# A change to a kernel

A Trainium2 kernel in raw Bass. Each change is traced through the code before it is run; then its result is given, and at the end why.

## The inputs

From the reference program:

~~~python
kernel_name = 'mk_gnn_preln_d2_gnn_r8_89a80f'
~~~

The reference program's inputs, by name, type and shape:

~~~text
x: float32 [6250, 64]
src: int32 [206250]
dst: int32 [206250]
edge_attr_64: float32 [206250, 64]
edge_weight: float32 [206250]
L0_gnn_W1: float32 [128, 64]
L0_gnn_b1: float32 [64]
L0_gnn_W2: float32 [64, 64]
L0_gnn_b2: float32 [64]
L0_gnn_U1: float32 [128, 64]
L0_gnn_c1: float32 [64]
L0_gnn_U2: float32 [64, 64]
L0_gnn_c2: float32 [64]
~~~

## The kernel

This version passes the check below. Parts that the changes do not touch are left out, as marked.

~~~python
from contextlib import ExitStack
import concourse.bass as bass
from concourse import mybir
ALU = mybir.AluOpType
ACT = mybir.ActivationFunctionType
F32 = mybir.dt.float32
I32 = mybir.dt.int32
BF16 = mybir.dt.bfloat16
F16 = mybir.dt.float16
AX_X = mybir.AxisListType.X
ds = bass.ds
P = 128
D = 64
T = 8
GE = P * T
W = 40
RING = 3
TWO = 2
NP = 125
BLK = 5
CN = NP * BLK
# ... lines 22 to 27 left out
SLACK = 31.0
WB = 112
STAGE = 4
QUAD = 4
LATE = 2
BACK = 6
SPLIT = 3
PIECES = 10
SLOTS = 4
ALONE = 6
def steps(eng, count, unroll, body):
    assert count % unroll == 0
# ... lines 40 to 44 left out
def piped(eng, count, unroll, stages, between=None, alone=None):
    assert count % unroll == 0
# ... lines 47 to 68 left out
def in_turns(eng, count, unroll, stages, alone):
    longest = max(lag for lag, _ in stages)
    whole = count // unroll
    assert alone % unroll == 0 and alone >= longest
# ... lines 73 to 86 left out
def wait_count(eng, sem, n):
    if n > 0:
        eng.wait_ge(sem, n)
def build(nc, x, src, dst, edge_attr, edge_weight, w1, b1, w2, b2, u1, c1, u2, c2, out):
# ... lines 91 to 93 left out
    CHUNKS = NB // BLK
    FULL = E // GE
    GROUPS = FULL + 1
    OVERLAP = FULL * GE - (E - GE)
    HALF = (GROUPS // 2 + 1, GROUPS // 2 - 1)
    BATCHES = GROUPS // 2
    TILES = GROUPS * T
    COLS = 2 * T * WT
    GC = T * WT
    ROW = NB * GC
    KEYS = NB * WT
    PARAMETERS = 9
    BADS = 2 * T + 6
    WINDOWS = -(-N // W)
    assert GROUPS % 2 == 0 and HALF[0] % 2 == 0 and max(HALF) <= P and KEYS <= 512
    assert N == NB * NP and NB == CHUNKS * BLK and CHUNKS % 2 == 0 and FULL % RING == 0
    per_group = N * GE / E
    SUMMED = [min(GROUPS, -int(-(CN * (c + 1) + SLACK) // per_group) + 1) for c in range(CHUNKS)]
    READY = [SUMMED[c] + 6 for c in range(CHUNKS)]
    QUADS = GROUPS // QUAD
    GAP = 4
    def ready_for(b):
        first = b // 2 * 2 if b // 2 < QUADS else b
        return sum(READY[c] <= 2 * first + 2 for c in range(CHUNKS - 1))
    waiting = [(c, q) for c in range(CHUNKS - 1) for q in range(QUADS) if c >= ready_for(2 * q)]
    LATE_AT, LATE_STEP, LATE_FRONT = {}, [], []
    late_of = [[] for _ in range(QUADS)]
    def updating(s):
        return any(SUMMED[c] <= s < SUMMED[c] + GAP for c in range(CHUNKS))
    for s in range(GROUPS):
        LATE_AT[s] = []
        if updating(s):
# ... lines 126 to 132 stand in the diff
                break
            waiting.pop(0)
            n = len(LATE_STEP)
            assert not late_of[q] or LATE_STEP[late_of[q][-1]] + 3 <= s
            LATE_FRONT.append(late_of[q][-1] if late_of[q] else None)
            late_of[q].append(n)
            LATE_STEP.append(s)
            LATE_AT[s].append((n, c, q))
    LATE_QUAD = [q for s in range(GROUPS) for _, _, q in LATE_AT[s]]
    def late_place(s, i):
        return max(i - 1, 0) if len(LATE_AT[s]) == 3 else i
    def late_by(s):
        return sum(at < s for at in LATE_STEP)
    def multiplied(b):
        return ready_for(b) + (len(late_of[b // 2]) if b // 2 < QUADS else 0)
    def direct_upto(b):
        return sum(ready_for(i) > 0 for i in range(b + 1))
    ENDS = QUADS + 1
    def groups_of(q):
        return min(QUAD, GROUPS - QUAD * q)
    def batches_of(q):
        return [b for b in (2 * q, 2 * q + 1) if 0 <= b < BATCHES]
    def chunks_left(q):
        return range(multiplied(2 * q), CHUNKS)
    FIRST_PIECE = [sum(len(chunks_left(i)) for i in range(q)) for q in range(ENDS + 1)]
    def has_body(g):
        return ready_for(g // 2) < CHUNKS - 1
    STEP = int(per_group)
    def window(b):
        return 2 * STEP * (b - 1)
    SHIFT = WB - 2 * STEP
    LAST_BATCH = [max(b for b in range(BATCHES) if b == 0 or window(b) < CN * (c + 1)) for c in range(CHUNKS)]
    assert all(window(b) + WB <= N + W for b in range(BATCHES))
    table1 = nc.dram_tensor("table1", (N, D), F32, kind="Internal").ap()
    table2 = nc.dram_tensor("table2", (N, D), F32, kind="Internal").ap()
    adjacency = nc.dram_tensor("adjacency", (GROUPS, P, ROW), F32, kind="Internal").ap()
    partial = nc.dram_tensor("partial", (P, BATCHES * COLS), F32, kind="Internal").ap()
# ... lines 170 to 176 stand in the diff
        def psum(name, shape):
            return ctx.enter_context(nc.psum_tensor(name, shape, F32))
        def sem(name):
            return ctx.enter_context(nc.semaphore(name))
        x_all = sb("x_all", [NP, NB * D])
        h2 = sb("h2", [NP, NB * D])
        cent = h2[:, :]
        row_all = h2[:, :]
        row_sum = sb("row_sum", [NP, NB])
        mean = sb("mean", [NP, NB])
        var = sb("var", [NP, NB])
        std = sb("std", [NP, NB])
        rstd = sb("rstd", [NP, NB])
        sq = sb("sq", [NP, 2, BC])
        nodes = sb("nodes", [P, 2 * N + W])
        hT = nodes[0:D + 1, 0:N]
        acc1 = nodes[0:D + 1, N:]
        sums1 = nodes[:, N:]
        beside = nodes[0:DEG + 1, 0:N]
        acc2 = nodes[0:D, 0:N + W]
        t_all = sb("t_stage", [P, 2, CN])
        t_stage = t_all[0:D + 1, :, :]
        stage = sb("stage", [P, max(STAGE * ROW, 10 * GE)])
        tiles = stage[:, 0:STAGE * ROW].rearrange("p (s h c) -> p s h c", s=STAGE, h=NB)
        early = stage[:, 0:10 * GE].rearrange("g (k h e) -> g k h e", k=5, h=2)
        wgt_g = early[:, 0]
# ... lines 203 to 227 left out
        node_off = sb("node_off", [P, BATCHES])
# ... lines 229 to 233 left out
        rings = sb("rings", [P, 3 * TWO * T * D + TWO * T * (D + 1)])
        eaT = rings[:, 0:TWO * T * D].rearrange("p (s a e) -> p s a e", s=TWO, e=P)
        pre = rings[:, TWO * T * D:2 * TWO * T * D].rearrange("p (s t f) -> p s t f", s=TWO, f=D)
        lo_g = rings[:, 0:2 * GE].rearrange("g (h e) -> g h e", h=2)
        ea_ring = rings[:, 2 * TWO * T * D:3 * TWO * T * D].rearrange("p (s f) -> p s f", s=TWO)
        hid = rings[:, 3 * TWO * T * D:].rearrange("p (s t f) -> p s t f", s=TWO, f=D + 1)
        rows = sb("rows", [P, RING, T, D])
        hot = sb("hot", [P, TWO, T, W])
        h_stage = hot[0:NP, :, :, :].rearrange("p s t w -> p (s t w)").rearrange("p (s f) -> p s f", s=2)
        hot_sum = sb("hot_sum", [P, TWO, W])
# ... lines 244 to 248 left out
        assert 2 * GROUPS * T <= 2 * (QW + PARTS * QW + KW) and PIECES * 4 * BLK * GC <= STAGE * ROW
# ... lines 250 to 263 left out
        assert STAGE * ROW + 2 * COLS + 2 * QCOLS <= 10 * GE
# ... lines 265 to 270 left out
        assert len(late_sum) == BACK
# ... lines 272 to 288 left out
        ea_bank = pair[0][:, 0, :]
        q_bank = pair[0][:, 1, :]
# ... lines 291 to 361 left out
        ea_loaded = [sem(f"ea_loaded{s}") for s in range(TWO)]
        ea_turned = sem("ea_turned")
        eaT_kept = sem("eaT_kept")
        q_made = sem("q_made")
        pre_made = sem("pre_made")
# ... lines 367 to 380 left out
        late_back = [sem(f"late_back{s}") for s in range(BACK)]
        late_stored = [sem(f"late_stored{s}") for s in range(BACK)]
        late_done = sem("late_done")
        late_kept = sem("late_kept")
# ... lines 385 to 388 left out
        x1_made = sem("x1_made")
# ... lines 390 to 434 left out
        def back_loads(n):
            return sum(LATE_FRONT[i] is not None or ready_for(2 * LATE_QUAD[i]) > 0
                       for i in range(n % BACK, n + 1, BACK))
# ... lines 438 to 444 left out
        def load_groups(eng, tile, dram, loaded):
            split = (HALF[0] - 1) * GE
            for h, g0, n, start in ((0, 1, HALF[0] - 1, 0), (1, 0, HALF[1], split)):
                many = n // 16 * 16
                of = dram[start:start + n * GE].rearrange("(g e) -> g e", e=GE)
                eng.dma_start(tile[g0:g0 + many, h, :], of[0:many, :]).then_inc(loaded, 16)
                eng.dma_start(tile[g0 + many:g0 + n, h, :], of[many:n, :]).then_inc(loaded, 16)
# ... lines 452 to 454 left out
        def _(sp):
# ... lines 456 to 461 left out
            for to, of in ((w1b2[0:D, 0:D], w1[D:2 * D, :]),
# ... lines 463 to 467 left out
                sp.dma_start(to, of).then_inc(par_loaded, 16)
            def load_ea(g, slot):
                wait_step(sp, ea_turned, g - TWO)
# ... lines 471 to 480 left out
            def store_adjacency(g):
                skip, last = ready_for(g // 2) * CW, (CHUNKS - 1) * CW
# ... lines 483 to 494 left out
            def load_late(n, c, q, fresh):
# ... lines 496 to 503 left out
                if front is not None:
                    sp.wait_ge(late_stored[front % BACK], 16 * (front // BACK + 1))
                elif ready_for(2 * q):
# ... lines 507 to 509 left out
                if front is not None or ready_for(2 * q):
                    if n >= BACK:
                        sp.wait_ge(late_stored[n % BACK], 16 * (n // BACK))
                    sp.dma_start(late_sum[n % BACK], sums_of(2 * q, 2)).then_inc(late_back[n % BACK], 16)
            def store_late(n, q):
                sp.wait_ge(late_kept, n + 1)
                sp.dma_start(sums_of(2 * q, 2), late_sum[n % BACK]).then_inc(late_stored[n % BACK], 16)
            def load_partial(q):
                wait_count(sp, u_kept, q - SLOTS + 1)
                n = len(batches_of(q))
                sp.dma_start(s_back[:, q % SLOTS, 0:n * COLS], sums_of(2 * q, n)).then_inc(s_loaded[q % SLOTS], 16)
            def load_piece(q, n, c):
                slot, many = n % PIECES, groups_of(q)
                wait_count(sp, piece_used, n - PIECES + 1)
                to = piece[:, slot, 0:many * CW]
                if c == CHUNKS - 1:
                    sp.dma_start(to, tail[q, :, 0:many * CW]).then_inc(piece_loaded[slot], 16)
                else:
                    sp.dma_start(to.rearrange("p (g w) -> p g w", g=many),
                                 adjacency[QUAD * q:QUAD * q + many, :, c * CW:(c + 1) * CW].rearrange("g p w -> p g w")
                                 ).then_inc(piece_loaded[slot], 16)
            def store_out(c, slot):
                store_rows(sp, c, slot)
            def fast_groups():
                for g in range(SLOTS):
                    load_ea(g, g % TWO)
                for s in range(GROUPS + 4):
                    if 1 <= s <= GROUPS:
                        store_adjacency(s - 1)
                    if s % 2 == 0 and s >= 4:
# ... lines 540 to 546 stand in the diff
                    for n, c, q in LATE_AT.get(s + 1, []):
                        load_late(n, c, q, q not in LATE_QUAD[:n])
            def fast_end():
                sp.wait_ge(direct_kept, direct_upto(BATCHES - 1))
                for s in range(STAGE):
                    sp.wait_ge(adj_stored[s], 16 * sum(has_body(g) for g in range(s, GROUPS, STAGE)))
                    sp.wait_ge(tail_stored[s], 16 * len(range(s, GROUPS, STAGE)))
# ... lines 554 to 562 stand in the diff
            def store_t2(c, slot):
                wait_step(sp, h2_staged, c)
                sp.dma_start(blocks(table2, c), by_block(chunked(row_all, c))).then_inc(t2_stored[slot], 16)
            sp.wait_ge(fast_made, 2)
            fast = sp.value_load(fast_i[0:1, 0:1], min_val=0, max_val=1)
            with sp.If(fast > 0):
                fast_groups()
                fast_end()
            with sp.Else():
                steps(sp, GROUPS, TWO, load_ea)
                steps(sp, CHUNKS, 2, store_t2)
                for s in range(2):
                    sp.wait_ge(t2_stored[s], 16 * CHUNKS // 2)
                steps(sp, CHUNKS, 2, store_out)
            for s in range(2):
                sp.wait_ge(t1_stored[s], 16 * CHUNKS // 2)
                sp.wait_ge(out_stored[s], 16 * CHUNKS // 2)
        @block.gpsimd
        def _(pool):
            pool.memset(eps[:, :], 1e-5).then_inc(consts_set, 1)
            pool.memset(ones[:, :], 1.0).then_inc(consts_set, 1)
            pool.memset(ident[:, :], 0.0).then_inc(pool_step, 1)
            pool.memset(w1b2[:, :], 0.0).then_inc(pool_step, 1)
            pool.memset(u1_deg[:, :], 0.0).then_inc(pool_step, 1)
            pool.wait_ge(pool_step, 3)
            pool.affine_select(out=ident[:, :], in_=ident[:, :], compare_op=ALU.not_equal, fill=1.0, base=0,
                               pattern=[[-1, P]], channel_multiplier=1).then_inc(consts_set, 1)
# ... lines 590 to 643 left out
            def gather1(g):
                if g >= RING:
                    pool.wait_ge(pre_made, g - RING + 1)
# ... lines 647 to 659 left out
            pool.wait_ge(pre_made, GROUPS)
# ... lines 661 to 670 left out
        def _(act):
            def square(n):
                def body(c, slot):
                    wait_step(act, ln_cent, c + (n - 1) * CHUNKS)
                    act.activation(sq[:, slot, :], chunked(cent, c), ACT.Square).then_inc(ln_sq, 1)
                return body
            def root(n):
                def body(c, slot):
                    wait_step(act, ln_var, c + (n - 1) * CHUNKS)
                    act.activation(of_chunk(std, c), of_chunk(var, c), ACT.Sqrt, bias=eps[0:NP, :],
                                   scale=1.0 / D).then_inc(ln_std, 1)
                return body
# ... lines 683 to 704 left out
            unrolled(CHUNKS, ((1, root(1)), (0, square(1)), (2, stage_hT), (3, stage_t1), (3, clear_first)), 10,
# ... lines 706 to 722 left out
            def keep_eaT(g, slot, bank):
                wait_step(act, ea_turned, g)
                wait_step(act, q_made, g - TWO)
                act.copy(eaT[:, slot, :, :].rearrange("p a e -> p (a e)"), bank).then_inc(eaT_kept, 1)
            def make_hid(g, slot):
                wait_step(act, pre_made, g)
                wait_step(act, group_done, g - TWO)
                act.activation(hid[:, slot, :, 0:D], pre[:, slot, :, :], ACT.Relu).then_inc(hid_made, 1)
            def keep_tile(g, t):
                i = g * T + t
                if t == 0 and g >= STAGE:
                    wait_count(act, adj_stored[g % STAGE], 16 * sum(has_body(i) for i in range(g % STAGE, g, STAGE)))
                    act.wait_ge(tail_stored[g % STAGE], 16 * (g // STAGE))
                    wait_count(act, direct_done, direct_upto((g - STAGE) // 2))
                act.wait_ge(tile_built, i + 1)
                act.copy(tiles[:, g % STAGE, :, t * WT:(t + 1) * WT],
                         build_bank[i % 3][:, 0:KEYS].rearrange("p (h w) -> p h w", w=WT)).then_inc(tile_kept, 1)
            def keep_partial(b):
                n = direct_upto(b)
                act.wait_ge(direct_done, n)
                if n > 2:
                    act.wait_ge(s_stored[n % 2], 16 * ((n - 1) // 2))
                act.copy(s_stage[:, n % 2, :], u_bank).then_inc(direct_kept, 1)
            def relu_g(c, half):
                cols = (0, SPLIT * NP) if half == 0 else (SPLIT * NP, CN)
                act.wait_ge(g_made, 2 * c + half + 1)
                wait_count(act, up_made, c)
                act.activation(t_stage[0:D, 0, cols[0]:cols[1]], mid_bank[0:D, 0:cols[1] - cols[0]],
                               ACT.Relu).then_inc(g_staged, 1)
            def clear_sums(c):
                last = N + W if c == CHUNKS - 1 else (c + 1) * CN
                act.wait_ge(g_made, 2 * c + 2)
                act.activation(acc2[:, c * CN:last], ones[0:D, 0:1].to_broadcast([D, last - c * CN]), ACT.Copy,
                               scale=0.0).then_inc(acc2_cleared, 1)
            def fast_groups():
# ... lines 758 to 777 stand in the diff
                            relu_g(c, 1)
                        if s == SUMMED[c] + 2:
                            clear_sums(c)
                        if s == SUMMED[c] + 3:
# ... lines 782 to 787 stand in the diff
                wait_count(act, f_made, 2 * (q - 1))
                act.copy(u_turn[:, q % 2, 0:n], turn_bank[q % 2][:, 0:n]).then_inc(u_turn_kept, 1)
            def fast_end():
                chunk = 0
                for q in range(ENDS):
                    keep_turned(q)
                    if q >= LAST_BATCH[chunk] // 2 + 4:
                        store_rows(act, chunk, chunk % 2)
                        chunk += 1
                for c in range(chunk, CHUNKS):
                    store_rows(act, c, c % 2)
            def stage_g(c, slot):
                wait_step(act, g_made, c)
                wait_step(act, up_made, c - 2)
                act.activation(t_stage[0:D, slot, :].rearrange("f (b n) -> f b n", n=NP),
                               wide(slot)[:, :, 0:NP], ACT.Relu).then_inc(g_staged, 1)
            def stage_a(c, slot):
                wait_step(act, a_turned, c - 2)
                act.copy(t_stage[0:D, slot, :], acc2[:, ds(c * CN, CN)]).then_inc(a_staged, 1)
            def slow_eaT(g, slot):
                keep_eaT(g, slot, pair[slot][:, 0, :])
            act.wait_ge(fast_made, 2)
            fast = act.value_load(fast_i[0:1, 0:1], min_val=0, max_val=1)
            with act.If(fast > 0):
                fast_groups()
                fast_end()
            with act.Else():
                act.wait_ge(table_turned, 20)
                act.wait_ge(kept_dve, 8)
                in_turns(act, GROUPS, TWO, ((2, make_hid), (0, slow_eaT)), ALONE)
                piped(act, CHUNKS, 2, ((0, stage_g), (2, root(2)), (1, square(2))))
# ... lines 819 to 824 left out
        def _(pe):
# ... lines 826 to 828 left out
            def turn_half(j):
                h, q = j // 2 % 2, j % 2
                n = HALF[h]
                of = (src_f, lo_g, wgt_g, key_g, rel_g)[j // 4]
                for t in range(4 * q, 4 * q + 4):
                    last = pe.transpose(pair[3][:, j % 2, (t % 4) * P:(t % 4) * P + n],
                                        of[0:n, h, t * P:(t + 1) * P], ident[0:n, 0:n])
# ... lines 836 to 903 left out
            def turn_ea(g, slot, bank):
                pe.wait_ge(ea_loaded[slot], g // TWO * 16 + 16) if isinstance(g, int) else \
                    pe.wait_ge(ea_loaded[slot], (g - slot) // TWO * 16 + 16)
                for a in range(T // 2):
                    last = pe.transpose(bank[:, a * P:(a + 1) * P],
                                        ea_ring[:, slot, a * P:(a + 1) * P], ident[:, :])
                last.then_inc(ea_turned, 1)
            def make_q(g, slot, bank):
                wait_step(pe, eaT_kept, g)
                for a in range(T // 2):
                    last = pe.matmul(bank[:, a * P:(a + 1) * P], eaT[:, slot, a, :], w1b2[:, :],
                                     start=True, stop=True)
                last.then_inc(q_made, 1)
# ... lines 917 to 921 left out
            def sum_hid(g, slot):
                wait_step(pe, hot_made, g)
                wait_step(pe, hid_made, g)
                wait_step(pe, acc_added, g - 1)
                for t in range(T):
                    pe.matmul(half_of(sum_bank, t)[:, 0:W], hid[:, slot, t, 0:D], hot[:, slot, t, :],
                              start=(t < 2), stop=(t >= T - 2))
                wait_step(pe, hot_summed, g)
                pe.matmul(sum_bank[D:P, W:2 * W], ones[:, 0:D], hot_sum[:, slot, :], start=True,
                          stop=True).then_inc(group_done, 1)
            def build_tile(g, t):
                i = g * T + t
                q, u = i // 4, i % 4
                if u == 0:
                    pe.wait_ge(quad_made, q + 1)
                wait_count(pe, tile_kept, i - 2)
                for k in range(PARTS):
                    last = pe.matmul(build_bank[i % 3][:, 0:KEYS], hot_w[q % 2][k][:, :, u], hot_key[q % 2][:, u, :],
                                     start=(k == 0), stop=(k == PARTS - 1))
                last.then_inc(tile_built, 1)
            def direct(b, half):
                many = ready_for(b) * BLK
                low, high = (0, many // 2) if half == 0 else (many // 2, many)
                if half == 0:
                    pe.wait_ge(tile_kept, (2 * b + 2) * T)
                    pe.wait_ge(h2_staged, ready_for(b))
                    wait_count(pe, direct_kept, direct_upto(b) - 1)
                slot = 2 * b % STAGE
                for h in range(low, high):
                    last = pe.matmul(half_of(u_bank, h), h2[:, h * D:(h + 1) * D], tiles[0:NP, slot:slot + 2, h, :],
                                     start=(h < 2), stop=(h >= many - 2))
                if half == 1:
                    last.then_inc(direct_done, 1)
            def late_products(s, first, upto):
                for i in range(first, upto):
                    n, c, q = LATE_AT[s][i]
                    if i == first:
                        wait_count(pe, late_kept, n)
                        wait_count(pe, x1_made, sum(SUMMED[k] < s for k in range(CHUNKS)))
                    pe.wait_ge(h2_staged, c + 1)
                    pe.wait_ge(late_loaded[n % LATE], 16 * (n // LATE + 1))
                    held = late_piece[0:NP, n % LATE, :].rearrange("p (g h c) -> p g h c", g=QUAD, c=GC)
                    at = late_place(s, i) * QCOLS
                    for h in range(BLK - 1):
                        pe.matmul(half_of(mid_bank, h)[:, at:at + QCOLS],
                                  h2[:, (c * BLK + h) * D:(c * BLK + h + 1) * D], held[:, :, h, :],
                                  start=(h < 2), stop=False)
                    for i in range(2):
                        last = pe.matmul(half_of(mid_bank, i)[:, at + i * COLS:at + (i + 1) * COLS],
                                         h2[:, (c * BLK + BLK - 1) * D:(c + 1) * BLK * D],
                                         held[:, 2 * i:2 * i + 2, BLK - 1, :], start=False, stop=True)
                    last.then_inc(late_done, 1)
            def late_apart(s):
                if len(LATE_AT.get(s, [])) == 3:
                    late_products(s, 0, 1)
            def late(s):
                many = len(LATE_AT.get(s, []))
                late_products(s, 1 if many == 3 else 0, many)
# ... lines 980 to 986 stand in the diff
                    pe.wait_ge(g_staged, 2 * c + 1)
                for w, of in ((u1_deg, beside), (w2u_twice, sums1)):
                    last = pe.matmul(mid_bank[0:D, 0:cols[1] - cols[0]], w[:, :],
                                     of[:, c * CN + cols[0]:c * CN + cols[1]], start=(w is u1_deg),
                                     stop=(w is w2u_twice))
                last.then_inc(g_made, 1)
            def make_up(c):
                pe.wait_ge(g_staged, 2 * c + 2)
                for b in range(BLK):
                    last = pe.matmul(mid_bank[0:NP, b * D:(b + 1) * D], t_stage[:, 0, b * NP:(b + 1) * NP],
                                     u2_s[:, :], start=True, stop=True)
                last.then_inc(up_made, 1)
            def fast_groups():
                turn_ea(0, 0, ea_bank)
# ... lines 1001 to 1033 stand in the diff
                for i, c in enumerate(chunks_left(q)):
                    n = FIRST_PIECE[q] + i
                    slot = n % PIECES
                    pe.wait_ge(piece_loaded[slot], 16 * (n // PIECES + 1))
                    if q == 0:
                        pe.wait_ge(h2_staged, c + 1)
                    held = piece[0:NP, slot, 0:many * CW].rearrange("p (g h c) -> p g h c", g=many, c=GC)
                    odd = c == CHUNKS - 1 and len(chunks_left(q)) % 2
                    for h in range(BLK - odd):
                        k = c * BLK + h
                        last = pe.matmul(half_of(bank, i + h)[:, 0:many * GC], h2[:, k * D:(k + 1) * D], held[:, :, h, :],
                                         start=(i == 0 and h < 2), stop=(not odd and k >= NB - 2))
                    if odd:
                        of = many // 2
                        for g in range(2):
                            last = pe.matmul(half_of(bank, g)[:, g * of * GC:(g + 1) * of * GC], h2[:, (NB - 1) * D:NB * D],
                                             held[:, g * of:(g + 1) * of, BLK - 1, :], start=False, stop=True)
                    last.then_inc(piece_used, 1)
            def turn_u(q):
                pe.wait_ge(u_kept, q + 1)
                wait_count(pe, u_turn_kept, q - 1)
                for i in range(len(batches_of(q))):
                    last = pe.matmul(turn_bank[q % 2][:, i * D:(i + 1) * D], u_side[:, q % 2, i * P:(i + 1) * P],
                                     twice[:, :], start=True, stop=True)
                last.then_inc(u_turned, 1)
            def put(b):
                q, i = b // 2, b % 2
                pe.wait_ge(u_turn_kept, q + 1)
                pe.wait_ge(place_made, b + 1)
                wait_count(pe, acc2_added, b - 1)
                wide_by = 2 * WB if b == 0 else WB
                pe.matmul(add_bank[i][:, 0:wide_by], u_turn[:, q % 2, i * D:(i + 1) * D],
# ... lines 1066 to 1071 stand in the diff
                    last = pe.transpose(mid_bank[0:NP, b * D:(b + 1) * D], acc2[:, n0:n0 + NP], ident[0:D, 0:D])
                last.then_inc(a_turned, 1)
            def fast_end():
                pe.wait_ge(twice_made, 1)
                pe.wait_ge(direct_kept, direct_upto(BATCHES - 1))
                for i in range(ENDS + 3):
                    if i < ENDS:
                        multiply(i)
                    if 1 <= i <= ENDS:
                        turn_u(i - 1)
                    for b in batches_of(i - 2):
                        put(b)
                    for c in range(CHUNKS):
                        if i == LAST_BATCH[c] // 2 + 3:
                            turn_sums(c)
            def slow_turn(g, slot):
                wait_step(pe, eaT_kept, g - TWO)
                turn_ea(g, slot, pair[slot][:, 0, :])
            def slow_q(g, slot):
                wait_step(pe, pre_made, g - TWO)
                make_q(g, slot, pair[slot][:, 1, :])
            def windows(product, made, g_made, g_done):
                hold()
                with pe.Fori(0, WINDOWS) as k:
                    pe.wait_ge(made, g_made * WINDOWS + k + 1)
                    product().then_inc(wseg_made, 1)
                    pe.wait_ge(wacc_added, g_done * WINDOWS + k + 1)
# ... lines 1099 to 1105 left out
            def slow_g(c, slot):
                wait_step(pe, g_staged, c - 2)
                for b0, nb in ((0, 4), (4, 1)):
                    for w, of in ((u1a, hT), (w2u, acc1)):
                        last = pe.matmul(wide(slot)[:, b0:b0 + nb, 0:NP], w[:, :],
                                         of[:, ds(c * CN + b0 * NP, nb * NP)].rearrange("f (b n) -> f b n", n=NP),
                                         start=(w is u1a), stop=(w is w2u))
                last.then_inc(g_made, 1)
            def slow_up(c, slot):
                wait_step(pe, g_staged, c)
                wait_step(pe, x1_made, c - 2)
# ... lines 1117 to 1131 left out
            with pe.Else():
                in_turns(pe, GROUPS, TWO, ((3, slow1), (0, slow_turn), (1, slow_q)), ALONE)
# ... lines 1134 to 1139 left out
        def _(dve):
# ... lines 1141 to 1307 left out
            def add_product(g, place, bank):
                slot = place % TWO
                gathered_wait(dve, g, place % RING, 0)
                wait_step(dve, q_made, g)
                wait_step(dve, hid_made, g - TWO)
                dve.tensor_tensor(pre[:, slot, :, :], rows[:, place % RING, :, :],
                                  bank.rearrange("p (t f) -> p t f", f=D), ALU.add).then_inc(pre_made, 1)
            def make_hot(g):
                wait_step(dve, group_done, g - TWO)
                dve.tensor_tensor(hot[:, g % TWO, :, :], iota_bc, over_window(rel[:, g, :]),
# ... lines 1318 to 1325 left out
            def sum_hot(g):
                wait_step(dve, hot_made, g)
                dve.tensor_reduce(hot_sum[:, g % TWO, :], hot[:, g % TWO, :, :].rearrange("p t w -> p w t"), AX_X,
# ... lines 1329 to 1343 left out
            def add_up(c, up):
                wait_step(dve, up_made, c)
                dve.tensor_tensor(chunked(x_all, c), chunked(x_all, c), up, ALU.add).then_inc(x1_made, 1)
                wait_step(dve, x1_made, c)
            def stage_h2(c, slot):
                normalise(2, c, chunked(row_all, c), h2_staged)
            def keep_late(s, first, upto):
                for i in range(first, upto):
                    n, c, q = LATE_AT[s][i]
                    if i == first:
                        dve.wait_ge(late_done, n + upto - first)
                    at = late_place(s, i) * QCOLS
                    to, of = late_sum[n % BACK], mid_bank[:, at:at + QCOLS]
                    if LATE_FRONT[n] is not None or ready_for(2 * q):
                        dve.wait_ge(late_back[n % BACK], 16 * back_loads(n))
                        dve.tensor_tensor(to, of, to, ALU.add).then_inc(late_kept, 1)
                    else:
                        if n >= BACK:
                            dve.wait_ge(late_stored[n % BACK], 16 * (n // BACK))
                        dve.tensor_copy(to, of).then_inc(late_kept, 1)
            def fast_groups():
                for s in range(GROUPS + 6):
                    if s < GROUPS:
                        add_product(s, s, q_bank)
                        make_hot(s)
                    if s == 0:
                        make_quad(0)
                        make_quad(1)
                    if 1 <= s <= GROUPS:
                        add_sums(s - 1)
# ... lines 1374 to 1380 stand in the diff
                        if q % 2 == 0 and len(LATE_AT.get(s, [])) == 3:
                            keep_late(s, 0, 1)
                    for c in range(CHUNKS):
                        if s == SUMMED[c] + 3:
                            add_up(c, mid_bank[0:NP, 0:BC])
                            centre(2)(c, 0)
                        if s == SUMMED[c] + 4:
# ... lines 1388 to 1393 stand in the diff
                dve.wait_ge(s_loaded[q % SLOTS], 16 * (q // SLOTS + 1))
                if q == 0:
                    dve.wait_ge(pads_cleared, 1)
                wait_count(dve, u_turned, q - 1)
                dve.tensor_tensor(u_side[:, q % 2, 0:many * D].rearrange("p (g c) -> p g c", g=many)[:, :, 0:GC],
                                  end_bank[q % 2][:, 0:many * GC].rearrange("p (g c) -> p g c", g=many),
                                  s_back[:, q % SLOTS, 0:many * GC].rearrange("p (g c) -> p g c", g=many),
                                  ALU.add).then_inc(u_kept, 1)
            def place(b):
                wide_by = 2 * WB if b == 0 else WB
                if b == 0:
                    dve.wait_ge(off_shifted, 1)
                wait_count(dve, f_made, b - 3)
                dve.tensor_scalar(place_hot[:, b % 4, 0:wide_by], iota[:, 0:wide_by], node_off[:, b:b + 1], None,
                                  ALU.is_equal).then_inc(place_made, 1)
            def put(b):
                dve.wait_ge(f_made, b + 1)
                wait_count(dve, acc2_added, b)
                if b == 0:
                    last = acc2[:, N + W - WB:N + W]
                    dve.tensor_tensor(last, last, add_bank[0][:, 0:WB], ALU.add)
                first, at = (0, WB) if b == 0 else (window(b), 0)
                to, of = acc2[:, first:first + WB], add_bank[b % 2][:, at:at + WB]
                dve.tensor_tensor(to, to, of, ALU.add).then_inc(acc2_added, 1)
            def fast_end():
                dve.wait_ge(tile_built, TILES)
# ... lines 1420 to 1454 left out
            def slow1(g, place):
                add_product(g, place, pair[place % TWO][:, 1, :])
# ... lines 1457 to 1470 left out
            with dve.Else():
                in_turns(dve, GROUPS, TWO * RING, ((3, slow1),), ALONE)
# ... lines 1473 to 1497 left out
~~~

## The check

Each version is built for the chip and then run in the instruction-level simulator with its race detector on. The run must end, and the outputs must be finite and agree with the reference within bounds. A version can fail by a data race, a semaphore race, a deadlock, NaN or inf, wrong values, a read of memory that it has not written, or a refusal by the build. The simulator fills memory that was never written with NaN and refuses most reads of bytes that still belong to an earlier tile.

## Change 1, to the kernel above

~~~diff
--- before.py
+++ after.py
@@ -126,7 +126,7 @@
             continue
         until = min([at for at in READY if at > s] + [GROUPS])
         due = sum(READY[c] <= s and QUAD * q + QUAD + 3 <= s for c, q in waiting)
-        upto = 3 if due > 2 * sum(not updating(i) for i in range(s, until)) else 2
+        upto = 3 if s < GROUPS - 1 and due > 2 * sum(not updating(i) for i in range(s, until)) else 2
         while waiting and len(LATE_AT[s]) < upto:
             c, q = waiting[0]
             if s < max(READY[c], QUAD * q + QUAD + 3):
@@ -170,7 +170,8 @@
     QCOLS = QUAD * GC
     CW = BLK * GC
     tail = nc.dram_tensor("tail", (ENDS, P, QUAD * CW), F32, kind="Internal").ap()
-    assert all(multiplied(b) > 0 for b in range(BATCHES))
+    assert all(multiplied(b) > 0 for b in range(BATCHES)) and SUMMED[CHUNKS - 1] == GROUPS
+    assert SUMMED[CHUNKS - 2] + 5 < GROUPS - 1 and ready_for(BATCHES - 2) > 0
     with ExitStack() as ctx:
         def sb(name, shape, dt=F32):
             return ctx.enter_context(nc.sbuf_tensor(name, shape, dt))
@@ -540,7 +541,7 @@
                         b = s // 2 - 2
                         if b < BATCHES and ready_for(b):
                             store_partial(b)
-                    for n, c, q in LATE_AT.get(s - 1, []):
+                    for n, c, q in LATE_AT.get(s - 1, []) if s < GROUPS else []:
                         store_late(n, q)
                     if SLOTS <= s + 4 < GROUPS:
                         load_ea(s + 4, s % TWO)
@@ -554,9 +555,17 @@
                 for s in range(2):
                     n = direct_upto(BATCHES - 1)
                     sp.wait_ge(s_stored[s], 16 * sum(i % 2 == s for i in range(1, n + 1)))
+                held = len(LATE_AT[GROUPS - 1])
                 for s in range(BACK):
-                    sp.wait_ge(late_stored[s], 16 * len(range(s, len(LATE_STEP), BACK)))
+                    sp.wait_ge(late_stored[s], 16 * len(range(s, len(LATE_STEP) - held, BACK)))
                 for q in range(ENDS):
+                    if q == 3:
+                        for n, c, of in LATE_AT[GROUPS - 1]:
+                            assert of > 6 and q not in LATE_QUAD[-held:]
+                            store_late(n, of)
+                    if q == 6:
+                        for s in range(BACK):
+                            sp.wait_ge(late_stored[s], 16 * len(range(s, len(LATE_STEP), BACK)))
                     load_partial(q)
                     for i, c in enumerate(chunks_left(q)):
                         load_piece(q, FIRST_PIECE[q] + i, c)
@@ -758,20 +767,19 @@
                 act.wait_ge(table_turned, 20)
                 keep_eaT(0, 0, ea_bank)
                 keep_eaT(1, 1, ea_bank)
-                for s in range(GROUPS + 6):
-                    if s < GROUPS:
-                        for t in range(3):
-                            keep_tile(s, t)
-                        make_hid(s, s % TWO)
-                        for t in range(3, T):
-                            keep_tile(s, t)
-                        if s + 2 < GROUPS:
-                            keep_eaT(s + 2, s % TWO, ea_bank)
+                for s in range(GROUPS - 1):
+                    for t in range(3):
+                        keep_tile(s, t)
+                    make_hid(s, s % TWO)
+                    for t in range(3, T):
+                        keep_tile(s, t)
+                    if s + 2 < GROUPS:
+                        keep_eaT(s + 2, s % TWO, ea_bank)
                     if s % 2 == 1 and s >= 3:
                         b = (s - 3) // 2
-                        if b < BATCHES and ready_for(b):
+                        if ready_for(b):
                             keep_partial(b)
-                    for c in range(CHUNKS):
+                    for c in range(CHUNKS - 1):
                         if s == SUMMED[c]:
                             relu_g(c, 0)
                         if s == SUMMED[c] + 1:
@@ -782,6 +790,19 @@
                             square(2)(c, 0)
                         if s == SUMMED[c] + 4:
                             root(2)(c, 0)
+                s, c = GROUPS - 1, CHUNKS - 1
+                make_hid(s, s % TWO)
+                for t in range(4):
+                    keep_tile(s, t)
+                relu_g(c, 0)
+                for t in range(4, T):
+                    keep_tile(s, t)
+                relu_g(c, 1)
+                keep_partial(BATCHES - 2)
+                clear_sums(c)
+                square(2)(c, 0)
+                root(2)(c, 0)
+                keep_partial(BATCHES - 1)
             def keep_turned(q):
                 n = len(batches_of(q)) * D
                 act.wait_ge(u_turned, q + 1)
@@ -980,7 +1001,7 @@
             def make_g(c, half):
                 cols = (0, SPLIT * NP) if half == 0 else (SPLIT * NP, CN)
                 if half == 0:
-                    wait_count(pe, late_kept, late_by(SUMMED[c]))
+                    wait_count(pe, late_kept, late_by(min(SUMMED[c], GROUPS - 1)))
                     pe.wait_ge(acc_added, SUMMED[c])
                     wait_count(pe, x1_made, c)
                 else:
@@ -1001,33 +1022,45 @@
                 pe.wait_ge(eaT_kept, 1)
                 turn_ea(1, 1, ea_bank)
                 make_q(0, 0, q_bank)
-                for s in range(GROUPS + 6):
-                    if s < GROUPS:
-                        for t in range(3):
-                            build_tile(s, t)
-                        if s + 1 < GROUPS:
-                            pe.wait_ge(pre_made, s + 1)
-                            make_q(s + 1, (s + 1) % TWO, q_bank)
-                        for t in range(3, 5):
-                            build_tile(s, t)
-                        late_apart(s)
-                        for t in range(5, T):
-                            build_tile(s, t)
-                        if s + 2 < GROUPS:
-                            pe.wait_ge(eaT_kept, s + 2)
-                            turn_ea(s + 2, s % TWO, ea_bank)
-                        sum_hid(s, s % TWO)
+                for s in range(GROUPS - 1):
+                    for t in range(3):
+                        build_tile(s, t)
+                    pe.wait_ge(pre_made, s + 1)
+                    make_q(s + 1, (s + 1) % TWO, q_bank)
+                    for t in range(3, 5):
+                        build_tile(s, t)
+                    late_apart(s)
+                    for t in range(5, T):
+                        build_tile(s, t)
+                    if s + 2 < GROUPS:
+                        pe.wait_ge(eaT_kept, s + 2)
+                        turn_ea(s + 2, s % TWO, ea_bank)
+                    sum_hid(s, s % TWO)
                     b = s // 2 - 1
-                    if 0 <= b < BATCHES and ready_for(b):
+                    if b >= 0 and ready_for(b):
                         direct(b, s % 2)
                     late(s)
-                    for c in range(CHUNKS):
+                    for c in range(CHUNKS - 1):
                         if s == SUMMED[c]:
                             make_g(c, 0)
                         if s == SUMMED[c] + 1:
                             make_g(c, 1)
                         if s == SUMMED[c] + 2:
                             make_up(c)
+                s, c = GROUPS - 1, CHUNKS - 1
+                sum_hid(s, s % TWO)
+                for t in range(4):
+                    build_tile(s, t)
+                make_g(c, 0)
+                for t in range(4, T):
+                    build_tile(s, t)
+                make_g(c, 1)
+                direct(BATCHES - 2, 1)
+                make_up(c)
+                direct(BATCHES - 1, 0)
+                direct(BATCHES - 1, 1)
+                pe.wait_ge(x1_made, CHUNKS)
+                late(s)
             def multiply(q):
                 bank, many = end_bank[q % 2], groups_of(q)
                 wait_count(pe, u_kept, q - 1)
@@ -1066,6 +1099,7 @@
                           place_hot[:, b % 4, 0:wide_by], start=True, stop=True).then_inc(f_made, 1)
             def turn_sums(c):
                 pe.wait_ge(acc2_added, LAST_BATCH[c] + 1)
+                pe.wait_ge(late_kept, len(LATE_STEP))
                 wait_count(pe, out_staged, c)
                 for b in range(BLK):
                     n0 = c * CN + b * NP
@@ -1374,7 +1408,8 @@
                     if s < GROUPS:
                         sum_hot(s)
                     many = len(LATE_AT.get(s - 1, []))
-                    keep_late(s - 1, 1 if many == 3 else 0, many)
+                    if s != GROUPS:
+                        keep_late(s - 1, 1 if many == 3 else 0, many)
                     for q in (2 * s + 2, 2 * s + 3):
                         if q < 2 * GROUPS:
                             make_quad(q)
@@ -1388,6 +1423,7 @@
                             variance(2)(c, 0)
                         if s == SUMMED[c] + 5:
                             stage_h2(c, 0)
+                keep_late(GROUPS - 1, 0, len(LATE_AT[GROUPS - 1]))
             def keep_u(q):
                 many = groups_of(q)
                 dve.wait_ge(piece_used, FIRST_PIECE[q + 1])
~~~

### Trace

1. Hunks, in order.
 - Planner: three late products are barred at `s = GROUPS-1`.
 - Two new asserts on `SUMMED` and `ready_for`.
 - SP: `store_late` for step `GROUPS-1` moves from the loop to `fast_end` at `q == 3`. The full `late_stored` wait moves to `q == 6`.
 - ACT: the loop ends at `GROUPS-2`, with a hand-written tail (`tiles`, `hid`, `t_stage`, `s_stage`, `acc2`).
 - PE `make_g`: the `late_kept` count is capped at `late_by(GROUPS-1)`.
 - PE: the loop ends at `GROUPS-2`, with a tail that runs `late(GROUPS-1)` last (`mid_bank`, `u_bank`, `build_bank`, `sum_bank`).
 - PE `turn_sums`: new `late_kept` wait.
 - DVE: `keep_late(GROUPS-1)` moves from step `GROUPS` to after the loop.

2. Asserts. `SUMMED[CHUNKS-1]` is `min(GROUPS, ceil((N + 31)/per_group) + 1)`. Since N/per_group = E/GE is at least FULL, the second term is at least FULL + 1 = GROUPS, so the value is GROUPS. The assert on the chunk before needs about 594/per_group to exceed roughly 7. `SHIFT = WB - 2 * STEP` suggests STEP of at most 56, which leaves about 10. `ready_for(BATCHES - 2) > 0` follows from chunks being ready long before the end. The lines that set N and E are left out.

3. Do the shortened loops drop any chunk step? For c up to CHUNKS-2 the last ACT action is at `SUMMED[c] + 4` and the last PE action at `SUMMED[c] + 2`. The assert puts `SUMMED[CHUNKS-2] + 5` below `GROUPS-1`, so both fall inside `range(GROUPS - 1)`. The last chunk, with SUMMED = GROUPS, is written out by hand in both tails. `direct(BATCHES-2, 0)` runs at s = GROUPS-2, because s//2 - 1 = BATCHES-2. Its half 1 and both halves of BATCHES-1 are in the PE tail. ACT's loop reaches `keep_partial(BATCHES-3)` at s = GROUPS-3, and the tail holds the other two. Nothing is lost.

4. Does the PE tail lock against the others? `sum_hid(GROUPS-1)` needs `hid_made`, and ACT now runs `make_hid` first. It also needs `hot_made` and `hot_summed`, which DVE produces at step GROUPS-1 before its `keep_late(GROUPS-2)`. That `keep_late` needs PE's `late(GROUPS-2)`, already issued. The last group's quads 2·GROUPS-2 and 2·GROUPS-1 are made at DVE step GROUPS-2.
 - Tiles 0 to 3 are built, and ACT keeps 0 to 3 before `relu_g(c, 0)`. Tile 4 waits for a count that is two tiles back, so it is met.
 - `make_g(c, 0)` waits `acc_added` = GROUPS, which DVE gives at step GROUPS from `group_done` of the `sum_hid` already issued.

5. Rest of the tail. `make_g(c, 1)` waits `g_staged` 2c+1 from `relu_g(c, 0)`. ACT then keeps tiles 4 to 7 and runs `relu_g(c, 1)`. `direct(BATCHES-2, 1)` gives `direct_done` for `keep_partial(BATCHES-2)`. `make_up` waits `g_staged` 2c+2. `direct(BATCHES-1, 0)` waits all tiles kept and `direct_kept` of the batch before, both earlier on ACT. ACT's `square` and `root` need DVE's `centre` and `variance`, which need `make_up`. Then `keep_partial(BATCHES-1)` follows. SP's store of batch BATCHES-3 at s = GROUPS-2 frees its `s_stage` slot. No cycle appears.

6. `mid_bank`: can the last `make_g` overwrite a late sum? The old wait covered `late_by(GROUPS)`; the new one covers every late step below GROUPS-1. Products of GROUPS-1 are not yet in the bank, because PE issues them last. `pe.wait_ge(x1_made, CHUNKS)` stands before `late(s)`, and x1_made rises on the very instruction that reads `mid_bank`, `add_up`. PE's writes therefore come after DVE's read. ACT's reads finished before `make_up` through `g_staged`. This bank is ordered.

7. After `late(GROUPS-1)`, DVE reads `mid_bank` in its trailing `keep_late`. The next printed PE writer there is `turn_sums`, and `pe.wait_ge(late_kept, len(LATE_STEP))` guards it. The `end_bank`, `turn_bank` and `add_bank` definitions are left out. The added guard in `turn_sums` alone fits these banks being other than `mid_bank`, though it does not prove that.

8. Does DVE skip or repeat a `keep_late`? At s = GROUPS, `if s != GROUPS` skips it. At GROUPS+1 and later, `LATE_AT.get` is empty. The front call `len(...) == 3` cannot hold at GROUPS-1, because the planner caps it at two. The trailing call runs from 0 to many, with `late_done` n + many, which equals PE's count. A fresh product waits `late_stored` of n - BACK. That entry is at least six places back and held entries are at most two, so SP stored it in its loop.

9. SP counts. In the loop, stores end with step GROUPS-2 (at s = GROUPS-1). `len(range(s, len(LATE_STEP) - held, BACK))` counts exactly those, since held ones are the highest n. Held stores are issued after that wait, and at most two n fall in distinct slots. At q == 6 the full counts are met only by full completion. If held is 0, both waits agree and the inner loop is empty.

10. DRAM order: could `load_partial` read a quad before its held store? Only quads 0 to 5 load before the q == 6 wait, and the assert `of > 6` holds held quads beyond those. Will that assert hold? Near the end the pending entries belong to chunk CHUNKS-2. After its READY, two or more go per step, so the quad at GROUPS-1 should be well above 6 or the list is empty. The exact plan is not formed here.

11. SP hang: at q == 3 `store_late` waits `late_kept`. DVE's trailing `keep_late` needs `late_back`, loaded at s = GROUPS-2, and PE's `late`, which precedes PE's `fast_end`. Neither needs SP's later pieces. At q below 3 the piece loads do not yet wait on `piece_used`, which PE's `multiply` supplies after its own tail.

12. SBUF reuse: `piece` loads may start while `late_piece` and the held `late_sum` are live. The piece space is bounded by `PIECES * 4 * BLK * GC <= STAGE * ROW`. Overwriting `tiles` is closed by SP's `direct_kept`, `adj_stored` and `tail_stored` waits. Where `late_sum`, `late_piece`, `s_back` and `u_side` lie is left out, so an overlap can be neither shown nor excluded.

13. `clear_sums(c)` writes `acc2` over `beside` and the first columns of `sums1`. It waits `g_made` 2c+2, after the last `make_g`, which itself follows every `add_sums`. The held late products read only `h2` chunks up to CHUNKS-2, while DVE writes the last chunk's columns.

14. No failing line was found. The riskiest new access is `late(GROUPS-1)` into `mid_bank` after the last update. It is closed by `pe.wait_ge(x1_made, CHUNKS)` before it and by the `late_kept` wait in `turn_sums` after it. The remaining risk is an unseen overlap of `late_sum` or `late_piece` with buffers of the end phase, then the `of > 6` assert. The forecast is a pass.

Verdict before the run: it passes the check (chance of passing: 77 in 100).

### Result

The version passed the check.

## Why change 1 passed

A near version deadlocked:

~~~text
DeadlockException: Deadlock detected!
simulate(): machine quiescent with 12 timeline(s) still parked — deadlock:
  Core 0: PE waits for DVE, DVE waits for PE.
  The program has branches, so an instruction said to be still to come may never run.
  Core 0: PE is stuck at I-36230 (EventSemaphore, just before kernel.py:1010): late_kept (Sem211) is 229 and must be >= 231. DVE I-49855 (TensorTensor, kernel.py:1393) would add 1, but comes 8 instructions after I-49840, where DVE is stuck; 1 more instruction would add to it.
[cut]
~~~

From that version to this one:

~~~diff
--- before.py
+++ after.py
@@ -1002,5 +1002,5 @@
                 cols = (0, SPLIT * NP) if half == 0 else (SPLIT * NP, CN)
                 if half == 0:
-                    wait_count(pe, late_kept, late_by(SUMMED[c]))
+                    wait_count(pe, late_kept, late_by(min(SUMMED[c], GROUPS - 1)))
                     pe.wait_ge(acc_added, SUMMED[c])
                     wait_count(pe, x1_made, c)
~~~

The easiest break was the last chunk's `make_g`, because PE now issues `late(GROUPS-1)` after it. A `late_kept` count that includes those products cannot be reached before `make_g`.

The code's rule decides it: a wait may ask only for increments whose causes do not depend on instructions behind that wait. `late_by(s)` counts entries with `at < s`. `min(SUMMED[c], GROUPS - 1)` therefore leaves out step `GROUPS-1`, while still covering the earlier products that used `mid_bank`.

The near version asked for `late_by(GROUPS)`. Its message shows PE at `late_kept` 229, needing 231. The two missing increments fit the two entries of `keep_late(GROUPS - 1, ...)`, which DVE runs after its loop. DVE was stuck 8 instructions earlier, likely at `wait_step(dve, up_made, c)` in `add_up`. `up_made` needs `make_up`, behind PE's wait, and the late products come after that again.

The cap gives up no ordering. `pe.wait_ge(x1_made, CHUNKS)` stands before `late(s)`, and `add_up`, which reads `mid_bank`, increments `x1_made`. `turn_sums` waits for `len(LATE_STEP)` before writing that bank again. A simulator pass settles nothing on a chip (not run).

The trace in hindsight. The forecast was right. Step 6 decided it: the new count covers steps below `GROUPS-1`, and `x1_made` orders the moved products. It treated the cap only as bank protection and never said that the old count would deadlock. Step 4 listed `acc_added` for `make_g` without its `late_kept` wait.

Step 10 did not show "two or more go per step": `len(LATE_AT[s]) < upto` makes two or three a ceiling, and `break` allows fewer.

Step 12 rested on left-out buffer layouts, step 7 on left-out bank definitions, and step 5 on the unprinted `variance`, while steps 2 and 10 did not work with the exact N and E. The pass settles the asserts, including `of > 6`, for this input, and shows no overlap or cycle that the checker detects.

To carry over. When a producer is moved behind a waiter on the same engine queue, recompute the waiter's count to leave out the moved increments, then check that another wait still orders the shared bank.
